# A change to a kernel

A Trainium2 kernel in Tile for eight cores. Each change is traced through the code before it is run; then its result is given, and at the end why.

## The inputs

From the reference program:

~~~python
kernel_name = 'mk_flamingo_gated_d1_seqx_r4_3bbf6c'
~~~

The reference program's inputs, by name, type and shape, before any split over the cores:

~~~text
x: bfloat16 [16, 256, 256]
ctx_1024: bfloat16 [16, 256, 256]
g_xattn: bfloat16 [1]
g_ffn: bfloat16 [1]
L0_xattn_Wq: bfloat16 [256, 256]
L0_xattn_bq: bfloat16 [256]
L0_xattn_Wk: bfloat16 [256, 256]
L0_xattn_bk: bfloat16 [256]
L0_xattn_Wv: bfloat16 [256, 256]
L0_xattn_bv: bfloat16 [256]
L0_xattn_Wo: bfloat16 [256, 256]
L0_xattn_bo: bfloat16 [256]
L0_ffn_w_router: bfloat16 [256, 8]
L0_ffn_w1: bfloat16 [8, 256, 512]
L0_ffn_w3: bfloat16 [8, 256, 512]
L0_ffn_w2: bfloat16 [8, 512, 256]
L0_ffn_ws1: bfloat16 [256, 512]
L0_ffn_ws3: bfloat16 [256, 512]
L0_ffn_ws2: bfloat16 [512, 256]
~~~

## The kernel

This version passes the check below.

~~~python
import math
from contextlib import nullcontext
from concourse import mybir
import concourse.bass as bass
from concourse.replica_groups import get_cc_xor_peer_info
dt = mybir.dt
AF = mybir.ActivationFunctionType
ALU = mybir.AluOpType
AX = mybir.AxisListType
BF, F32 = dt.bfloat16, dt.float32
WIDTH = ((128,) * 8, (128, 112, 96, 88, 80, 72, 64, 56))
START = [[sum(row[:i]) for i in range(9)] for row in WIDTH]
UNSAFE_SQ = (4.0 * 60.0) ** 2
NTANH = 2
WARM = {"w0": (6, 512)}
COLD = (0, 1, 2, 3, 4, 5, 6, 7, 8, 14)
ENG = {'H00': 'v', 'H01': 'a', 'H02': 'a', 'H03': 'a', 'H04': 'v', 'H05': 'a', 'H06': 'a', 'H07': 'a', 'H10': 'a', 'H11': 'a', 'H12': 'a', 'H13': 'v', 'H14': 'a', 'H15': 'v', 'H16': 'a', 'H17': 'a', 'Wk': 'a', 'Wq': 'a', 'Wv': 'v', 'ct0': 'a', 'ct1': 'a', 'ga00': 'aa', 'ga01': 'aa', 'ga10': 'aa', 'ga11': 'aa', 'gt00': 'a', 'gt01': 'a', 'gt10': 'a', 'gt11': 'a', 'kp00': 'a', 'kp01': 'a', 'kp10': 'a', 'kp11': 'v', 'pc0': 'v', 'pc1': 'v', 'pc2': 'v', 'pc3': 'v', 'qp00h0': 'a', 'qp00h1': 'a', 'qp01h0': 'v', 'qp01h1': 'v', 'qp1h0': 'v', 'qp1h1': 'a', 'xt00': 'v', 'xt01': 'v', 'xt1': 'v'}
ORDER = """
w0* ct0* xl00* Wk* Wq* xt00* bias* kp00* Wv* qp00h0* S0* kp01* qp00h1* S1* ct1* xl01* vp0* S2* xt01* PV0* kp10* S3* qp01h0* PV1* kp11* qp01h1* S4* PV2* vp1* S5* PV3* nm0* gates* xr00* Wo* S6* PV4* pa0* xl10* xl11* S7* PV5* pb0* xr01* xr10* xr11* xt1* PV6* qp1h0* qp1h1* bounds* S8* PV7* nm1* pc0* S9* PV8* pa1* S10* PV9* pb1* S11* PV10* pc1* S12* PV11* nm2* rt0* sg00* S13* PV12* pa2* gb00* S14* PV13* pb2* sg01* gb01* fl0* S15* PV14* pc2* ga00* PV15* nm3* ga01* sh0* pa3* G00* pb3* gs0* gt00* G01* H00* pc3* rt1* so1* ft* gt01* G02* H01* C00* gb10* fl1* G03* H02* C01* G04* gb11* H03* C02* G05* H04* C03* ga10* G06* H05* C04* ga11* G07* H06* C05* gs1* sg10* H07* C06* sg11* C07* FIN0 gt10* sh1* gt11* G10* G11* H10* G12* H11* C10* G13* H12* C11* G14* H13* C12* G15* H14* C13* G16* H15* C14* G17* H16* C15* H17* C16* C17*
"""
def input_shard_spec():
    ax = ("core_a", "core_b", "hbm")
    return {"x": (ax, None, None), "ctx_1024": (ax, None, None)}
def kernel(tc, ins, outs):
    nc = tc.nc
    x, ctx, out = ins["x"], ins["ctx_1024"], outs[0]
    w = {k[3:]: v for k, v in ins.items() if k.startswith("L0_")}
    with (
        tc.sbuf_pool(name="cst", bufs=1) as C,
        tc.sbuf_pool(name="wk", bufs=3) as W,
        tc.sbuf_pool(name="wr", bufs=1) as WR,
        tc.sbuf_pool(name="ws", bufs=5) as WS,
        tc.psum_pool(name="ps2", bufs=2) as P2,
        tc.psum_pool(name="ps3", bufs=3) as P3,
        tc.psum_pool(name="ps1", bufs=1) as P1,
    ):
        ones = C.tile([128, 128], BF, name="ones")
        nc.vector.memset(ones[:], 1.0)
        zrow = C.tile([128, 512], BF, name="zrow")
        nc.vector.memset(zrow[:], 0.0)
        ident = C.tile([128, 128], BF, name="ident")
        nc.gpsimd.affine_select(out=ident[:], in_=ones[:], compare_op=ALU.is_equal, fill=0.0, base=0,
                                pattern=[[-1, 128]], channel_multiplier=1)
        mhalf = C.tile([128, 2], F32, name="mhalf")
        nc.vector.memset(mhalf[:], -0.5)
        wn = {nm: C.tile([128, 2, 256], BF, name=nm + "_n") for nm in ("Wk", "Wq", "Wv", "Wo")}
        x_sb = C.tile([128, 2, 2, 256], BF, name="x_sb")
        c_sb = C.tile([128, 2, 2, 256], BF, name="c_sb")
        def ldw(eng, nm):
            eng.dma_start(out=wn[nm][:], in_=w["xattn_" + nm][:, :].rearrange("(t p) d -> p t d", p=128))
        def ldc(eng, b):
            eng.dma_start(out=c_sb[:, b], in_=ctx[b].rearrange("(t p) d -> p t d", p=128))
        def ldx(eng, g):
            eng.dma_start(out=x_sb[:, g], in_=x[:, g * 128:(g + 1) * 128, :].rearrange("b p d -> p b d"))
        bqr = C.tile([1, 256], BF, name="bqr")
        bvb = C.tile([128, 256], BF, name="bvb")
        bob = C.tile([128, 256], BF, name="bob")
        gx = C.tile([128, 2], BF, name="gx")
        wr = C.tile([128, 2, 8], BF, name="wr")
        ldx(nc.sync, 0)
        ldc(nc.scalar, 0)
        ldw(nc.sync, "Wk")
        ldw(nc.scalar, "Wq")
        warm = C.tile([128, 2], F32, name="warm")
        nc.scalar.activation(warm[:], mhalf[:], AF.Exp)
        nc.sync.dma_start(out=bqr[:], in_=w["xattn_bq"][None, :])
        ldw(nc.sync, "Wv")
        nc.sync.dma_start(out=bvb[:], in_=w["xattn_bv"][None, :].to_broadcast([128, 256]))
        ldc(nc.sync, 1)
        ldx(nc.sync, 1)
        nc.sync.dma_start(out=gx[:, 0:1], in_=ins["g_xattn"][None, :].to_broadcast([128, 1]))
        nc.sync.dma_start(out=gx[:, 1:2], in_=ins["g_ffn"][None, :].to_broadcast([128, 1]))
        ldw(nc.sync, "Wo")
        nc.sync.dma_start(out=bob[:], in_=w["xattn_bo"][None, :].to_broadcast([128, 256]))
        nc.sync.dma_start(out=wr[:], in_=w["ffn_w_router"][:, :].rearrange("(k p) e -> p k e", p=128))
        w1 = C.tile([128, 9, 2, 512], BF, name="w1")
        w3 = C.tile([128, 9, 2, 512], BF, name="w3")
        w2 = C.tile([128, 9, 4, 256], BF, name="w2")
        ws1, ws3, ws2 = w1[:, 8], w3[:, 8], w2[:, 8]
        nc.sync.dma_start(out=ws1, in_=w["ffn_ws1"][:, :].rearrange("(k p) h -> p k h", p=128))
        nc.sync.dma_start(out=ws3, in_=w["ffn_ws3"][:, :].rearrange("(k p) h -> p k h", p=128))
        nc.sync.dma_start(out=ws2, in_=w["ffn_ws2"][:, :].rearrange("(k p) d -> p k d", p=128))
        for e in range(8):
            nc.sync.dma_start(out=w1[:, e], in_=w["ffn_w1"][e].rearrange("(k p) h -> p k h", p=128))
            nc.sync.dma_start(out=w3[:, e], in_=w["ffn_w3"][e].rearrange("(k p) h -> p k h", p=128))
            nc.sync.dma_start(out=w2[:, e], in_=w["ffn_w2"][e].rearrange("(k p) d -> p k d", p=128))
        pm = P1.tile([128, 512], F32, name="pm", tag="o")
        def warm_pe(n, cols=512):
            for _ in range(n):
                nc.tensor.matmul(pm[:, 0:cols], ones[:], zrow[:, 0:cols], start=True, stop=True)
        V = C.tile([128, 2, 2, 16, 17], BF, name="V")
        nc.gpsimd.memset(V[:, :, :, :, 16:17], 1.0)
        hb = C.tile([128, 8], BF, name="hb")
        with nc.allow_low_precision("sums of zeros and a single one"):
            nc.vector.tensor_reduce(hb[:], ident[:].rearrange("p (j d) -> p j d", d=16), axis=AX.X, op=ALU.add)
        mcol = C.tile([128, 2], F32, name="mcol")
        nc.vector.tensor_reduce(mcol[:], hb[:].rearrange("p (i r) -> p r i", r=2), axis=AX.X, op=ALU.add)
        ltri = C.tile([128, 128], BF, name="ltri")
        nc.gpsimd.affine_select(out=ltri[:], in_=ones[:], compare_op=ALU.is_gt, fill=0.0, base=0,
                                pattern=[[1, 128]], channel_multiplier=-1)
        iota1 = C.tile([128, 128], BF, name="iota1")
        nc.gpsimd.iota(iota1[:], pattern=[[1, 128]], base=1, channel_multiplier=0, allow_small_or_imprecise_dtypes=True)
        bcol = C.tile([128, 2], F32, name="bcol")
        tg = C.tile([128, 2], F32, name="tg")
        rare = []
        def wk():
            return WR if rare else W
        def pmt(shape, dtype, name):
            if not rare:
                return P3.tile(shape, dtype, name=name, tag="m")
            flat = rare[0][:, 0:math.prod(shape[1:])]
            if len(shape) == 2:
                return flat
            return flat.rearrange("p (a b) -> p a b", a=shape[1])
        def tr(dst, src):
            if rare:
                nc.tensor.matmul(dst, src, ident[:], start=True, stop=True)
            else:
                nc.tensor.transpose(dst, src, ident[:])
        def copy(eng, dst, src):
            if eng == "a":
                nc.scalar.copy(dst, src)
            else:
                nc.vector.tensor_copy(dst, src)
        tbo = C.tile([128, 256], F32, name="tbo")
        tg3 = C.tile([128, 3], F32, name="tg3")
        wT = {nm: C.tile([128, 2, 256], BF, name=nm + "_T") for nm in wn}
        wkT, wqT, wvT, woT = (wT[nm] for nm in ("Wk", "Wq", "Wv", "Wo"))
        def warm(n, cols):
            warm_pe(n, cols)
            yield
        def wtrans(nm, eng):
            pt = pmt([128, 2, 2, 128], BF, name="pt")
            for k in range(2):
                for r in range(2):
                    tr(pt[:, k, r, :], wn[nm][:, r, k * 128:(k + 1) * 128])
            yield
            src = pt[:].rearrange("p k r f -> p k (r f)")
            if nm == "Wo":
                nc.vector.tensor_scalar(woT[:], src, tg[:, 0:1], None, ALU.mult)
            else:
                copy(eng, wT[nm][:], src)
            yield
        def ctrans(b, eng):
            pt = pmt([128, 2, 2, 128], BF, name="pt")
            for t in range(2):
                for k in range(2):
                    tr(pt[:, k, t, :], c_sb[:, b, t, k * 128:(k + 1) * 128])
            yield
            copy(eng, cT[:, b], pt[:].rearrange("p k r f -> p k (r f)"))
            yield
        def bias():
            for h in range(2):
                nc.tensor.matmul(pm[:, h:h + 1], bqr[:, h * 128:(h + 1) * 128], ones[0:1, 0:1], start=True, stop=True)
            yield
            nc.vector.tensor_copy(bcol[:], pm[:, 0:2])
            yield
        def gates():
            nc.scalar.activation(tg[:], gx[:], AF.Tanh)
            yield
            for i, s in enumerate((1.0 / 3.0, 1.0 / 6.0, 2.0 / 3.0)):
                nc.gpsimd.tensor_scalar(tg3[:, i:i + 1], tg[:, 1:2], s, None, ALU.mult)
            yield
            nc.gpsimd.tensor_scalar(tbo[:], bob[:], tg[:, 0:1], None, ALU.mult)
            yield
        def resid(g, b):
            nc.gpsimd.tensor_tensor(xb[:, g, b, :], tbo[:], x_sb[:, g, b, :], ALU.add)
            yield
        def layernorm(src, dst):
            st = wk().tile([128, 6], F32, name="st", tag="st")
            mv = wk().tile([128, 2], F32, name="mv", tag="mv", bufs=4)
            nc.vector.bn_stats(st[:], src)
            nc.vector.bn_aggr(mv[:], st[:])
            ve = wk().tile([128, 1], F32, name="ve", tag="ve")
            nc.vector.tensor_scalar(ve[:], mv[:, 1:2], 1e-5, None, ALU.add)
            yield
            rs = wk().tile([128, 1], F32, name="rs", tag="rs", bufs=4)
            nc.gpsimd.tensor_tensor(rs[:], ve[:], mhalf[:, 0:1], ALU.pow)
            yield
            nc.vector.tensor_scalar(dst, src, mv[:, 0:1], rs[:], ALU.subtract, ALU.mult)
            yield
        def xln(g, b):
            yield from layernorm(x_sb[:, g, b], xn[:, g, b])
        kT = C.tile([128, 2, 2, 256], BF, name="kT")
        qr = C.tile([128, 2, 2, 256], BF, name="qr")
        qT = C.tile([128, 2, 2, 2, 2, 128], BF, name="qT")
        xn = C.tile([128, 2, 2, 256], BF, name="xn")
        cT = C.tile([128, 2, 2, 256], BF, name="cT")
        xnT = C.tile([128, 2, 2, 256], BF, name="xnT")
        def kproj(b, h, eng):
            pp = pmt([128, 256], F32, name="pp")
            for k in range(2):
                nc.tensor.matmul(pp[:], wkT[:, k, h * 128:(h + 1) * 128], cT[:, b, k, :], start=k == 0, stop=k == 1)
            yield
            copy(eng, kT[:, b, h], pp[:])
            yield
        def vproj(b):
            pp = pmt([128, 2, 256], F32, name="pp")
            for t in range(2):
                for k in range(2):
                    nc.tensor.matmul(pp[:, t, :], cT[:, b, k, t * 128:(t + 1) * 128], wvT[:, k, :], start=k == 0, stop=k == 1)
            yield
            for t in range(2):
                nc.vector.tensor_tensor(V[:, b, t, :, 0:16], pp[:, t].rearrange("p (h d) -> p h d", d=16),
                                        bvb[:].rearrange("p (h d) -> p h d", d=16), ALU.add)
                yield
        def xtrans(g, bs, eng):
            n = len(bs)
            pt = pmt([128, 2, n * 128], BF, name="pt")
            for i, b in enumerate(bs):
                for k in range(2):
                    tr(pt[:, k, i * 128:(i + 1) * 128], xn[:, g, b, k * 128:(k + 1) * 128])
            yield
            copy(eng, xnT[:, g, :, bs[0] * 128:(bs[0] + n) * 128], pt[:])
            yield
        def qproj(g, bs, h, eng):
            n = len(bs) * 128
            cols = slice(bs[0] * 128, bs[0] * 128 + n)
            pp = pmt([128, n], F32, name="pp")
            for k in range(2):
                nc.tensor.matmul(pp[:], wqT[:, k, h * 128:(h + 1) * 128], xnT[:, g, k, cols], start=k == 0, stop=k == 1)
            yield
            if eng == "a":
                nc.scalar.activation(qr[:, g, h, cols], pp[:], AF.Identity, bias=bcol[:, h:h + 1])
            else:
                nc.vector.tensor_scalar(qr[:, g, h, cols], pp[:], bcol[:, h:h + 1], None, ALU.add)
            yield
            for par in range(2):
                nc.vector.tensor_scalar(qT[:, g, par, h].rearrange("p b t -> p (b t)")[:, cols], qr[:, g, h, cols],
                                        mcol[:, par:par + 1], None, ALU.mult)
            yield
        x2 = C.tile([128, 2, 2, 256], F32, name="x2")
        xb = C.tile([128, 2, 2, 256], F32, name="xb")
        xn2 = C.tile([128, 2, 2, 256], BF, name="xn2")
        xn2T = C.tile([128, 2, 2, 256], BF, name="xn2T")
        pos, pTs = {}, {}
        def S(j, keep_warm):
            g, b, h, ip = j // 8, (j // 4) % 2, (j // 2) % 2, 2 * (j % 2)
            ps = P2.tile([128, 2, 2, 2, 128], F32, name="ps", tag="s")
            if keep_warm:
                nc.tensor.matmul(ps[:, 0].rearrange("p a b c -> p (a b c)"), ones[:], zrow[:], start=True, stop=True)
            for kc in range(2):
                for i in range(2):
                    r = 32 * (ip + i)
                    nc.tensor.matmul(ps[:, i, kc], kT[r:r + 32, b, h, kc * 128:(kc + 1) * 128],
                                     qT[r:r + 32, g, :, h, b, :], start=True, stop=True)
            yield
            pT = wk().tile([128, 2, 2, 2, 128], BF, name="pT", tag="pT", bufs=4)
            nc.scalar.activation(pT[:], ps[:], AF.Exp, scale=0.25)
            pTs[j] = pT
            yield
        def PV(j):
            b, h, ip = (j // 4) % 2, (j // 2) % 2, 2 * (j % 2)
            if j // 4 not in pos:
                pos[j // 4] = P1.tile([128, 16, 17], F32, name="po", tag="o")
            po, pT = pos[j // 4], pTs[j]
            for i in range(2):
                for par in range(2):
                    hd = h * 8 + 2 * (ip + i) + par
                    for kc in range(2):
                        nc.tensor.matmul(po[:, hd, :], pT[:, i, kc, par, :], V[:, b, kc, hd, :], start=kc == 0, stop=kc == 1)
            yield
        ons, oTs = {}, {}
        def norm(u):
            po = pos[u]
            rec = wk().tile([128, 16], F32, name="rec", tag="rec")
            nc.vector.reciprocal(rec[:], po[:, :, 16])
            on = wk().tile([128, 256], BF, name="on", tag="on")
            nc.vector.tensor_tensor(on[:].rearrange("p (h d) -> p h d", d=16), po[:, :, 0:16],
                                    rec[:].unsqueeze(2).to_broadcast([128, 16, 16]), ALU.mult)
            ons[u] = on
            yield
        def post1a(u):
            g, b = u // 2, u % 2
            on = ons[u]
            pt = pmt([128, 256], BF, name="pt")
            for k in range(2):
                tr(pt[:, k * 128:(k + 1) * 128], on[:, k * 128:(k + 1) * 128])
            yield
            oT = wk().tile([128, 256], BF, name="oT", tag="oT")
            nc.vector.tensor_copy(oT[:], pt[:])
            oTs[u] = oT
            yield
        def post1b(u):
            g, b = u // 2, u % 2
            oT = oTs[u]
            pw = pmt([128, 256], F32, name="pw")
            for k in range(2):
                nc.tensor.matmul(pw[:], oT[:, k * 128:(k + 1) * 128], woT[:, k, :], start=k == 0, stop=k == 1)
            yield
            nc.vector.tensor_tensor(x2[:, g, b, :], pw[:], xb[:, g, b, :], ALU.add)
            yield from layernorm(x2[:, g, b, :], xn2[:, g, b, :])
        lgs = [C.tile([128, 2, 8], F32, name=f"lg{g}") for g in range(2)]
        def post2(u, eng):
            g, b = u // 2, u % 2
            pt2 = pmt([128, 2, 128], BF, name="pt2")
            for k in range(2):
                tr(pt2[:, k, :], xn2[:, g, b, k * 128:(k + 1) * 128])
            yield
            copy(eng, xn2T[:, g, :, b * 128:(b + 1) * 128], pt2[:])
            yield
            pl = pmt([128, 8], F32, name="pl")
            for k in range(2):
                nc.tensor.matmul(pl[:], xn2T[:, g, k, b * 128:(b + 1) * 128], wr[:, k, :], start=k == 0, stop=k == 1)
            yield
            nc.vector.tensor_copy(lgs[g][:, b, :], pl[:])
            yield
        M = C.tile([128, 2, 2, 8], BF, name="M")
        cwb = C.tile([128, 2, 2, 8], BF, name="cwb")
        rks = [C.tile([128, 2, 8], F32, name=f"rk{g}") for g in range(2)]
        cw2 = C.tile([128, 2, 9], F32, name="cw2")
        onr = C.tile([128, 2, 256], BF, name="onr")
        csort = C.tile([128, 2, 8], F32, name="csort")
        ctop = C.tile([128, 2, 8], F32, name="ctop")
        which = C.tile([128, 2, 8, 8], F32, name="which")
        eidx = C.tile([1, 2, 8], dt.int32, name="eidx")
        efl = C.tile([128, 2, 8], F32, name="efl")
        rss = C.tile([128, 2, 2, 8], F32, name="rss")
        cws = C.tile([128, 2, 2, 8], BF, name="cws")
        width = C.tile([128, 2, 8], F32, name="width")
        nc.gpsimd.memset(width[:, 0], WIDTH[0][0] + 0.75)
        for i in range(8):
            nc.gpsimd.memset(width[:, 1, i:i + 1], WIDTH[1][i] + 0.75)
        etab = C.tile([128, 9], F32, name="etab")
        turns = C.tile([1, 1], dt.int32, name="turns")
        code = C.tile([1, 2], dt.int32, name="code")
        codes = [None, None]
        frac = C.tile([128, 9], F32, name="frac")
        nc.gpsimd.iota(frac[:], pattern=[[1, 9]], base=0, channel_multiplier=0, allow_small_or_imprecise_dtypes=True)
        unsafe = C.tile([1, 1], F32, name="unsafe")
        def bounds():
            sqk = C.tile([128, 2, 2, 256], BF, name="sqk")
            sqq = C.tile([128, 2, 2, 256], BF, name="sqq")
            for b in range(2):
                nc.gpsimd.tensor_tensor(sqk[:, b], kT[:, b], kT[:, b], ALU.mult)
                yield
            for g in range(2):
                nc.gpsimd.tensor_tensor(sqq[:, g], qr[:, g], qr[:, g], ALU.mult)
                yield
            pb = pmt([128, 2, 8, 8], F32, name="pb")
            for i, sq in enumerate((sqk, sqq)):
                for j in range(8):
                    nc.tensor.matmul(pb[:, i, j, :], sq[:, j // 4, (j // 2) % 2, (j % 2) * 128:(j % 2 + 1) * 128], hb[:], start=True, stop=True)
            yield
            mk = wk().tile([128, 2], BF, name="mk", tag="mk")
            nc.vector.tensor_reduce(mk[:], pb[:].rearrange("p i j h -> p i (j h)"), axis=AX.X, op=ALU.max)
            yield
            pk = pmt([1, 2, 128], F32, name="pk")
            for i in range(2):
                nc.tensor.matmul(pk[:, i, :], mk[:, i:i + 1], ident[:], start=True, stop=True)
            yield
            kk = wk().tile([1, 2], F32, name="kk", tag="kk")
            nc.vector.tensor_reduce(kk[:], pk[:], axis=AX.X, op=ALU.max)
            nc.vector.tensor_scalar(unsafe[:], kk[:, 0:1], kk[:, 1:2], UNSAFE_SQ, ALU.mult, ALU.is_gt)
            nc.vector.tensor_scalar(unsafe[:], unsafe[:], 16.0, None, ALU.mult)
            yield
        def order(g):
            nc.vector.max(ctop[:, g], csort[:, g])
            nc.vector.tensor_tensor(which[:, g], csort[:, g].unsqueeze(1).to_broadcast([128, 8, 8]),
                                    ctop[:, g].unsqueeze(2).to_broadcast([128, 8, 8]), ALU.is_equal)
            by = which[:, g].unsqueeze(1).to_broadcast([128, 2, 8, 8])
            tmp = wk().tile([128, 2, 8, 8], F32, name="tmp", tag="tmp", bufs=1)
            nc.vector.tensor_tensor(tmp[:], rks[g][:].unsqueeze(2).to_broadcast([128, 2, 8, 8]), by, ALU.mult)
            nc.vector.tensor_reduce(rss[:, g], tmp[:], axis=AX.X, op=ALU.add)
            yield
            tmp = wk().tile([128, 2, 8, 8], F32, name="tmp", tag="tmp", bufs=1)
            nc.vector.tensor_tensor(tmp[:, 0], which[:, g], frac[:, 0:8].unsqueeze(1).to_broadcast([128, 8, 8]), ALU.mult)
            nc.vector.tensor_reduce(efl[:, g], tmp[:, 0], axis=AX.X, op=ALU.add)
            nc.vector.tensor_copy(eidx[:, g], efl[0:1, g])
            yield
            tmp = wk().tile([128, 2, 8, 8], F32, name="tmp", tag="tmp", bufs=1)
            nc.vector.tensor_tensor(tmp[:], cwb[:, g].unsqueeze(2).to_broadcast([128, 2, 8, 8]),
                                    which[:, g].unsqueeze(1).to_broadcast([128, 2, 8, 8]), ALU.mult)
            with nc.allow_low_precision("one nonzero term"):
                nc.vector.tensor_reduce(cws[:, g], tmp[:], axis=AX.X, op=ALU.add)
            yield
        every = [[C.tile([128, 8, 256], BF, name=f"every{g}{b}") for b in range(2)] for g in range(2)]
        def flags(g):
            for half in every[g]:
                nc.gpsimd.memset(half[:], 0.0)
            yield
            cf = wk().tile([1, 8], F32, name="cf", tag="cf")
            nc.vector.tensor_tensor(cf[:], (ctop if g else csort)[0:1, g], width[0:1, g], ALU.is_gt)
            if g:
                nc.vector.scalar_tensor_tensor(cf[:], frac[0:1, 0:8], 1.0, cf[:], ALU.add, ALU.mult)
            cs = wk().tile([1, 1], F32, name="cs", tag="cs")
            nc.vector.tensor_reduce(cs[:], cf[:], axis=AX.X, op=ALU.max if g else ALU.add)
            nc.vector.tensor_tensor(cs[:], cs[:], unsafe[:], ALU.add)
            nc.vector.tensor_copy(code[:, g:g + 1], cs[:])
            yield
            codes[g] = nc.values_load(code[0:1, g:g + 1], min_val=0, max_val=24)
            yield
        def run(gen):
            for _ in gen:
                pass
        def overflow(g):
            if g == 0:
                run(order(0))
            nc.vector.tensor_copy(etab[:, 0:8], efl[:, g])
            tmp = wk().tile([128, 2, 8], F32, name="tmp", tag="tmp", bufs=1)
            nc.vector.tensor_tensor(tmp[:], rss[:, g], width[:, g].unsqueeze(1).to_broadcast([128, 2, 8]), ALU.is_gt)
            nc.vector.tensor_tensor(tmp[:], tmp[:], cws[:, g], ALU.mult)
            nc.vector.tensor_scalar(cw2[:, :, 0:8], tmp[:], tg3[:, 2:3], None, ALU.mult)
            nc.vector.tensor_copy(turns[:], code[:, g:g + 1])
        def redo(g, big):
            kf = kT[:].rearrange("p b h t -> p (b h t)")
            vf, of = V[:].rearrange("p b k h d -> p (b k h d)"), onr[:].rearrange("p b d -> p (b d)")
            qf, hbf = qr[:, g].rearrange("p h t -> p (h t)"), wk().tile([128, 8], F32, name="hbf", tag="ex")
            nc.vector.tensor_copy(hbf[:], hb[:])
            with tc.For_i(0, 2) as b:
                ps, pt = rare[0][:, 0:256], rare[0][:, 256:512].rearrange("p (k f) -> p k f", k=2)
                with tc.For_i(0, 2) as h:
                    po = big[:, 0, 0:17]
                    kh = wk().tile([128, 256], BF, name="kh", tag="kh", bufs=1)
                    qh = wk().tile([128, 128], BF, name="qh", tag="qh", bufs=1)
                    vh = wk().tile([128, 2, 136], BF, name="vh", tag="vh", bufs=1)
                    oh = wk().tile([128, 128], F32, name="oh", tag="oh", bufs=1)
                    nc.vector.tensor_copy(kh[:], kf[:, bass.ds(h * 256 + b * 512, 256)])
                    nc.vector.tensor_copy(qh[:], qf[:, bass.ds(h * 256 + b * 128, 128)])
                    for k in range(2):
                        nc.vector.tensor_copy(vh[:, k], vf[:, bass.ds(h * 136 + b * 544 + k * 272, 136)])
                    with tc.For_i(0, 8) as j:
                        q1 = wk().tile([128, 128], BF, name="q1", tag="q1", bufs=1)
                        nc.vector.tensor_scalar(q1[:], qh[:], hbf[:, bass.ds(j, 1)], None, ALU.mult)
                        nc.tensor.matmul(ps, q1[:], kh[:], start=True, stop=True)
                        mx = wk().tile([128, 1], F32, name="mx", tag="mx")
                        nc.vector.tensor_reduce(mx[:], ps, axis=AX.X, op=ALU.max)
                        nc.vector.tensor_scalar(mx[:], mx[:], -0.25, None, ALU.mult)
                        pe = wk().tile([128, 256], BF, name="pe", tag="on")
                        nc.scalar.activation(pe[:], ps, AF.Exp, bias=mx[:], scale=0.25)
                        for k in range(2):
                            tr(pt[:, k], pe[:, k * 128:(k + 1) * 128])
                        pT = wk().tile([128, 2, 128], BF, name="pTr", tag="oT")
                        nc.vector.tensor_copy(pT[:], pt)
                        v1 = wk().tile([128, 2, 17], BF, name="v1", tag="v1", bufs=1)
                        nc.vector.tensor_copy(v1[:], vh[:, :, bass.ds(j * 17, 17)])
                        for k in range(2):
                            nc.tensor.matmul(po, pT[:, k], v1[:, k], start=k == 0, stop=k == 1)
                        rec = wk().tile([128, 1], F32, name="rec", tag="rec")
                        nc.vector.reciprocal(rec[:], po[:, 16:17])
                        nc.vector.tensor_scalar(oh[:, bass.ds(j * 16, 16)], po[:, 0:16], rec[:], None, ALU.mult)
                    nc.vector.tensor_copy(of[:, bass.ds(h * 128 + b * 256, 128)], oh[:])
            for b in range(2):
                u = 2 * g + b
                ons[u] = onr[:, b]
                run(post1a(u))
                run(post1b(u))
                run(post2(u, "v"))
            run(route(g))
            nc.vector.tensor_scalar(cw2[:, :, 0:8], cwb[:, g], tg3[:, 2:3], None, ALU.mult)
            nc.vector.tensor_copy(cw2[:, :, 8:9], tg3[:, 0:1].unsqueeze(1).to_broadcast([128, 2, 1]))
            nc.vector.tensor_copy(etab[:], frac[:])
            nc.vector.memset(turns[:], 9)
            nc.vector.memset(accs[g][:], 0.0)
        def dense(g, i, big):
            w1f, w3f = (wt[:].rearrange("p e k h -> p (e k h)") for wt in (w1, w3))
            w2f, cwf = w2[:].rearrange("p e c d -> p (e c d)"), cw2[:].rearrange("p t e -> p (t e)")
            py2 = rare[0][:].rearrange("p (t f) -> p t f", t=2)
            eint = wk().tile([1, 1], dt.int32, name="eint", tag="eint")
            nc.vector.tensor_copy(eint[:], etab[0:1, bass.ds(i, 1)])
            e = nc.tensor.value_load(eint[0:1, 0:1], min_val=0, max_val=8)
            hs = wk().tile([128, 4, 256], BF, name="hs", tag="hs", bufs=2)
            for cp in range(2):
                p = big[:].rearrange("p w (c f) -> p w c f", c=2)
                for wi, wf in enumerate((w1f, w3f)):
                    for ci in range(2):
                        c = cp * 2 + ci
                        for k in range(2):
                            nc.tensor.matmul(p[:, wi, ci, :], wf[:, bass.ds(e * 1024 + (k * 512 + c * 128), 128)], xn2T[:, g, k, :],
                                             start=k == 0, stop=k == 1)
                run(act_mul(hs[:, cp * 2:cp * 2 + 2, :], p[:, 0], p[:, 1], [128, 2, 256], False, None))
            for t in range(2):
                py = py2[:, t]
                for c in range(4):
                    nc.tensor.matmul(py, hs[:, c, t * 128:(t + 1) * 128], w2f[:, bass.ds(e * 1024 + c * 256, 256)], start=c == 0, stop=c == 3)
                nc.vector.scalar_tensor_tensor(x2[:, g, t, :], py, cwf[:, bass.ds(i + t * 9, 1)], x2[:, g, t, :], ALU.mult, ALU.add)
        def route(g):
            lg, rk = lgs[g], rks[g]
            m8 = wk().tile([128, 2, 8], F32, name="m8", tag="m8")
            for b in range(2):
                nc.vector.max(m8[:, b, :], lg[:, b, :])
            nc.vector.tensor_tensor(M[:, g], lg[:], m8[:, :, 1:2].to_broadcast([128, 2, 8]), ALU.is_ge)
            df = wk().tile([128, 2, 8], F32, name="df", tag="df")
            nc.vector.tensor_tensor(df[:], lg[:], m8[:, :, 0:1].to_broadcast([128, 2, 8]), ALU.subtract)
            yield
            pr = pmt([128, 3, 8], F32, name="pr")
            nc.tensor.matmul(pr[:, 0, :], ltri[:], M[:, g, 0, :], start=True, stop=True)
            nc.tensor.matmul(pr[:, 1, :], ltri[:], M[:, g, 1, :], start=True, stop=False)
            nc.tensor.matmul(pr[:, 1, :], ones[:], M[:, g, 0, :], start=False, stop=True)
            for b in range(2):
                nc.tensor.matmul(pr[:, 2, :], ones[:], M[:, g, b, :], start=b == 0, stop=b == 1)
            yield
            nc.vector.scalar_tensor_tensor(rk[:], pr[:, 0:2], 1.0, M[:, g], ALU.add, ALU.mult)
            nc.vector.scalar_tensor_tensor(csort[:, g], frac[:, 0:8], 1.0 / 16.0, pr[:, 2], ALU.mult, ALU.add)
            yield
            ex = wk().tile([128, 2, 8], F32, name="ex", tag="ex")
            nc.scalar.activation(ex[:], df[:], AF.Exp)
            yield
            sm = wk().tile([128, 2], F32, name="sm", tag="sm")
            nc.vector.tensor_reduce(sm[:], ex[:], axis=AX.X, op=ALU.add)
            rc = wk().tile([128, 2], F32, name="rc", tag="rc")
            nc.vector.reciprocal(rc[:], sm[:])
            nc.vector.tensor_tensor(ex[:], ex[:], M[:, g], ALU.mult)
            nc.vector.tensor_tensor(cwb[:, g], ex[:], rc[:].unsqueeze(2).to_broadcast([128, 2, 8]), ALU.mult)
            yield
        def act_mul(h_out, p1, p3, shape, tanh_form, scal):
            full, n = [128, shape[1], 512 // shape[1]], shape[2]
            sl = wk().tile(full, BF, name="sl", tag="sl")[:, :, 0:n]
            if tanh_form:
                nc.scalar.activation(sl, p1, AF.Tanh, scale=0.5)
                yield
                u = wk().tile(full, BF, name="u", tag="u")[:, :, 0:n]
                nc.vector.scalar_tensor_tensor(u, sl, 1.0, p1, ALU.add, ALU.mult)
                sl = u
            else:
                nc.scalar.activation(sl, p1, AF.Silu)
                yield
            if scal is None:
                nc.vector.tensor_tensor(h_out, p3, sl, ALU.mult)
            else:
                nc.vector.scalar_tensor_tensor(h_out, p3, scal, sl, ALU.mult, ALU.mult)
            yield
        accs, hss = {}, {}
        def SG1(g, cp, tanh_form):
            if g not in hss:
                hss[g] = wk().tile([128, 4, 256], BF, name="hs", tag="hs", bufs=2)
            hs = hss[g]
            p = P2.tile([128, 2, 2, 256], F32, name="p", tag="s")
            for wi, wt in enumerate((ws1, ws3)):
                for ci in range(2):
                    c = cp * 2 + ci
                    for k in range(2):
                        nc.tensor.matmul(p[:, wi, ci, :], wt[:, k, c * 128:(c + 1) * 128], xn2T[:, g, k, :],
                                         start=k == 0, stop=k == 1)
            yield
            yield from act_mul(hs[:, cp * 2:cp * 2 + 2, :], p[:, 0], p[:, 1], [128, 2, 256], tanh_form, tg3[:, 1:2] if tanh_form else tg3[:, 0:1])
        def SG2(g, acc=None):
            if acc is None:
                acc = (P1 if g else P3).tile([128, 2, 256], F32, name="acc", tag="mo"[g])
                accs[g] = acc
            hs = hss[g]
            for t in range(2):
                for c in range(4):
                    nc.tensor.matmul(acc[:, t, :], hs[:, c, t * 128:(t + 1) * 128], ws2[:, c, :], start=t + c == 0, stop=False,
                                     skip_group_check=True)
            yield
        Gs = [C.tile([128, 2, START[g][7] + 128], BF, name=f"G{g}") for g in range(2)]
        nc.gpsimd.memset(Gs[1][:, :, START[1][8]:], 0.0)
        own = {}
        def fetch():
            for i in range(8):
                e = nc.sync.value_load(eidx[0:1, 1, i:i + 1], min_val=0, max_val=7)
                wx = own[i] = WS.tile([128, 2, 2, 512], BF, name="wx", tag="wx")
                for j, nm in enumerate(("w1", "w3")):
                    nc.sync.dma_start(out=wx[:, j], in_=w["ffn_" + nm][bass.ds(e, 1)].rearrange("o (k p) h -> p (o k) h", p=128))
                yield
        def ranks(g):
            return rss[:, 1] if g else rks[0]
        def weights(g):
            return cws[:, 1] if g else cwb[:, 0]
        GTs = [C.tile([128, 8, 2, 128], BF, name=f"GT{g}") for g in range(2)]
        xgs = [C.tile([128, 2, START[g][8]], BF, name=f"xg{g}") for g in range(2)]
        csls = [C.tile([128, 8], F32, name=f"csl{g}") for g in range(2)]
        def Gbuild(g, hf):
            for e in range(4 * hf, 4 * hf + 4):
                for t in range(2):
                    nc.vector.tensor_scalar(Gs[g][:, t, START[g][e]:START[g][e + 1]], iota1[:, 0:WIDTH[g][e]], ranks(g)[:, t, e:e + 1], None, ALU.is_equal)
                yield
        def gather(g, hf, eng):
            px = P2.tile([128, 2, 512], F32, name="px", tag="s")
            lo, hi = START[g][4 * hf], START[g][4 * hf + 4]
            for k in range(2):
                for t in range(2):
                    nc.tensor.matmul(px[:, k, 0:hi - lo], xn2[:, g, t, k * 128:(k + 1) * 128], Gs[g][:, t, lo:hi], start=t == 0, stop=t == 1)
            yield
            for k in range(2):
                copy(eng[k], xgs[g][:, k, lo:hi], px[:, k, 0:hi - lo])
                yield
        def gslot(g, ntanh):
            pc = pmt([128, 8], F32, name="pc")
            for e in range(8):
                for t in range(2):
                    nc.tensor.matmul(pc[:, e:e + 1], Gs[g][:, t, START[g][e]:START[g][e] + 128], weights(g)[:, t, e:e + 1], start=t == 0, stop=t == 1)
            yield
            if ntanh:
                nc.vector.tensor_scalar(csls[g][:, 0:ntanh], pc[:, 0:ntanh], tg3[:, 0:1], None, ALU.mult)
            nc.vector.tensor_scalar(csls[g][:, ntanh:8], pc[:, ntanh:8], tg3[:, 2:3], None, ALU.mult)
            yield
        def gtrans(g, hf, eng):
            pg = pmt([128, 4, 2, 128], BF, name="pg")
            for e in range(4):
                for t in range(2):
                    tr(pg[:, e, t, :], Gs[g][:, t, START[g][4 * hf + e]:START[g][4 * hf + e] + 128])
            yield
            copy(eng, GTs[g][:, 4 * hf:4 * hf + 4], pg[:])
            yield
        hts, yss = {}, {}
        def G1(g, i, tanh_form):
            n, lo = WIDTH[g][i], START[g][i]
            p = P2.tile([128, 2, 4, 128], F32, name="p", tag="s")
            for wi, wt in enumerate((own[i][:, 0], own[i][:, 1]) if g else (w1[:, i], w3[:, i])):
                for c in range(4):
                    for k in range(2):
                        nc.tensor.matmul(p[:, wi, c, 0:n], wt[:, k, c * 128:(c + 1) * 128],
                                         xgs[g][:, k, lo:lo + n], start=k == 0, stop=k == 1)
            yield
            h = wk().tile([128, 4, 128], BF, name="h", tag="h")[:, :, 0:n]
            hts[g, i] = h
            yield from act_mul(h, p[:, 0, :, 0:n], p[:, 1, :, 0:n], [128, 4, n], tanh_form, None)
        def G2(g, i, eng):
            h, n, e = hts[g, i], WIDTH[g][i], i
            w2f = w2[:].rearrange("p e c d -> p (e c d)")
            if g:
                e = nc.tensor.value_load(eidx[0:1, 1, i:i + 1], min_val=0, max_val=7)
            py = pmt([128, 256], F32, name="py")
            for c in range(4):
                nc.tensor.matmul(py[0:n], h[:, c, :], w2f[:, bass.ds(e * 1024 + c * 256, 256)], start=c == 0, stop=c == 3)
            yield
            ys = wk().tile([128, 256], BF, name="ys", tag="ys")
            if eng == "a":
                nc.scalar.mul(ys[0:n], py[0:n], csls[g][0:n, i:i + 1])
            else:
                nc.vector.tensor_scalar(ys[0:n], py[0:n], csls[g][0:n, i:i + 1], None, ALU.mult)
            yss[g, i] = ys
            yield
        def SC(g, i):
            n = WIDTH[g][i]
            for t in range(2):
                nc.tensor.matmul(accs[g][:, t, :], GTs[g][0:n, i, t, :], yss[g, i][0:n], start=False, stop=i == 7 and t == 1, skip_group_check=True)
            yield
        mine = C.tile([128, 2, 2, 256], BF, name="mine")
        def finish(g):
            def total():
                for b in range(2):
                    nc.vector.tensor_tensor(mine[:, g, b], accs[g][:, b], x2[:, g, b], ALU.add)
            total()
            with tc.If(codes[g] > 0):
                rare.append(P3.tile([128, 512], F32, name="rare", tag="m"))
                big = P2.tile([128, 2, 512], F32, name="big", tag="s")
                with tc.If(codes[g] > 15) as c:
                    redo(g, big)
                with c.Else():
                    overflow(g)
                n = nc.values_load(turns[0:1, 0:1], min_val=1, max_val=9)
                with tc.For_i(0, n) as i:
                    dense(g, i, big)
                total()
            rare.clear()
        def send(g, cc):
            pieces = [(b, slice(64 * h, 64 * h + 64), cc.sems[4 * g + 2 * b + h]) for b in range(2) for h in range(2)]
            for arm in tc.SwitchCoreId([mybir.EngineType.Pool], n=128):
                r = arm.logical % 8
                to = get_cc_xor_peer_info(arm.logical, r)
                for b, rows, sem in pieces:
                    cc.remote_dma(every[g][b][rows, r, :], mine[rows, g, b], remote_sem=sem, pid=to.peer_pid,
                                  routing_id=to.peer_routing_id, dma_engine_mask=to.peer_dma_mask)
                if r == 0:
                    inc = sum(get_cc_xor_peer_info(arm.logical + q, q).peer_dma_mask.bit_count() for q in range(8))
                    for b, rows, sem in pieces:
                        cc.wait_inc(sem, inc, acquire=[every[g][b][rows]])
            for b, rows, sem in pieces:
                dst = out[:, g * 128:(g + 1) * 128, :].rearrange("(r b) p d -> b p r d", b=2)[b]
                nc.sync.dma_start(out=dst[rows], in_=every[g][b][rows])
        NT = NTANH
        steps = {}
        def add(name, gen, *args):
            steps[name] = gen(*args)
        E = ENG
        for n, (k, c) in WARM.items():
            add(n, warm, k, c)
        for nm in wn:
            add(nm, wtrans, nm, E.get(nm, "v"))
        add("bias", bias)
        add("gates", gates)
        add("bounds", bounds)
        for b in range(2):
            add(f"ct{b}", ctrans, b, E.get(f"ct{b}", "v"))
            add(f"vp{b}", vproj, b)
            for h in range(2):
                add(f"kp{b}{h}", kproj, b, h, E.get(f"kp{b}{h}", "v"))
        for g in range(2):
            for b in range(2):
                add(f"xr{g}{b}", resid, g, b)
                add(f"xl{g}{b}", xln, g, b)
        for nm, g, bs in (("00", 0, (0,)), ("01", 0, (1,)), ("1", 1, (0, 1))):
            add("xt" + nm, xtrans, g, bs, E.get("xt" + nm, "v"))
            for h in range(2):
                add(f"qp{nm}h{h}", qproj, g, bs, h, E.get(f"qp{nm}h{h}", "v"))
        for j in range(16):
            add(f"S{j}", S, j, j not in COLD)
            add(f"PV{j}", PV, j)
        for u in range(4):
            add(f"nm{u}", norm, u)
            add(f"pa{u}", post1a, u)
            add(f"pb{u}", post1b, u)
            add(f"pc{u}", post2, u, E.get(f"pc{u}", "v"))
        for g in range(2):
            nt = NT if g == 0 else 0
            add(f"rt{g}", route, g)
            if g:
                add("so1", order, 1)
                add("ft", fetch)
            add(f"fl{g}", flags, g)
            for hf in range(2):
                add(f"sg{g}{hf}", SG1, g, hf, g == 0)
                add(f"gb{g}{hf}", Gbuild, g, hf)
                add(f"ga{g}{hf}", gather, g, hf, E.get(f"ga{g}{hf}", "av"))
                add(f"gt{g}{hf}", gtrans, g, hf, E.get(f"gt{g}{hf}", "v"))
            add(f"sh{g}", SG2, g)
            add(f"gs{g}", gslot, g, nt)
            for e in range(8):
                add(f"G{g}{e}", G1, g, e, e < nt)
                add(f"H{g}{e}", G2, g, e, E.get(f"H{g}{e}", "a"))
                add(f"C{g}{e}", SC, g, e)
        first, last = ORDER.split("FIN0")
        def part(g, names):
            with nullcontext():
                for name in names.split():
                    for _ in steps[name[:-1]]:
                        pass
            finish(g)
        part(0, first)
        with tc.collective(replica_groups=[list(range(8))], shared_outs=[h[:] for pair in every for h in pair], sems=8) as cc:
            send(0, cc)
            part(1, last)
            send(1, cc)
~~~

## The check

Each version is built for the chip and then run in the instruction-level simulator with its race detector on. The run must end, and the outputs must be finite and agree with the reference within bounds. A version can fail by a data race, a semaphore race, a deadlock, NaN or inf, wrong values, a read of memory that it has not written, or a refusal by the build. The simulator fills memory that was never written with NaN and refuses most reads of bytes that still belong to an earlier tile. Tile gives a tile its slot at its first write; tiles of one tag take their slots in the order in which the code first writes them, while other ready work may be reordered; a deadlock over slots is found when the kernel is built.

## Change 1, to the kernel above

~~~diff
--- before.py
+++ after.py
@@ -1,5 +1,4 @@
 import math
-from contextlib import nullcontext
 from concourse import mybir
 import concourse.bass as bass
 from concourse.replica_groups import get_cc_xor_peer_info
@@ -13,10 +12,22 @@
 UNSAFE_SQ = (4.0 * 60.0) ** 2
 NTANH = 2
 WARM = {"w0": (6, 512)}
-COLD = (0, 1, 2, 3, 4, 5, 6, 7, 8, 14)
-ENG = {'H00': 'v', 'H01': 'a', 'H02': 'a', 'H03': 'a', 'H04': 'v', 'H05': 'a', 'H06': 'a', 'H07': 'a', 'H10': 'a', 'H11': 'a', 'H12': 'a', 'H13': 'v', 'H14': 'a', 'H15': 'v', 'H16': 'a', 'H17': 'a', 'Wk': 'a', 'Wq': 'a', 'Wv': 'v', 'ct0': 'a', 'ct1': 'a', 'ga00': 'aa', 'ga01': 'aa', 'ga10': 'aa', 'ga11': 'aa', 'gt00': 'a', 'gt01': 'a', 'gt10': 'a', 'gt11': 'a', 'kp00': 'a', 'kp01': 'a', 'kp10': 'a', 'kp11': 'v', 'pc0': 'v', 'pc1': 'v', 'pc2': 'v', 'pc3': 'v', 'qp00h0': 'a', 'qp00h1': 'a', 'qp01h0': 'v', 'qp01h1': 'v', 'qp1h0': 'v', 'qp1h1': 'a', 'xt00': 'v', 'xt01': 'v', 'xt1': 'v'}
+COLD = (0, 1, 2, 3, 4, 5, 6, 7, 9, 15)
+ENG = {'H00': 'v', 'H01': 'a', 'H02': 'a', 'H03': 'v', 'H04': 'v', 'H05': 'a', 'H06': 'v', 'H07': 'a', 'H10': 'a', 'H11': 'a', 'H12': 'v', 'H13': 'v', 'H14': 'v', 'H15': 'a', 'H16': 'v', 'H17': 'a', 'Wk': 'a', 'Wq': 'a', 'Wv': 'a', 'ct0': 'a', 'ct1': 'v', 'ga00': 'aa', 'ga01': 'aa', 'ga10': 'aa', 'ga11': 'aa', 'gt00': 'a', 'gt01': 'a', 'gt10': 'a', 'gt11': 'a', 'kp00': 'a', 'kp01': 'a', 'kp10': 'v', 'kp11': 'v', 'pc0': 'v', 'pc1': 'a', 'pc2': 'a', 'pc3': 'v', 'qp00h0': 'a', 'qp00h1': 'v', 'qp01h0': 'v', 'qp01h1': 'v', 'qp1h0': 'v', 'qp1h1': 'v', 'xt00': 'a', 'xt01': 'v', 'xt1': 'v'}
 ORDER = """
-w0* ct0* xl00* Wk* Wq* xt00* bias* kp00* Wv* qp00h0* S0* kp01* qp00h1* S1* ct1* xl01* vp0* S2* xt01* PV0* kp10* S3* qp01h0* PV1* kp11* qp01h1* S4* PV2* vp1* S5* PV3* nm0* gates* xr00* Wo* S6* PV4* pa0* xl10* xl11* S7* PV5* pb0* xr01* xr10* xr11* xt1* PV6* qp1h0* qp1h1* bounds* S8* PV7* nm1* pc0* S9* PV8* pa1* S10* PV9* pb1* S11* PV10* pc1* S12* PV11* nm2* rt0* sg00* S13* PV12* pa2* gb00* S14* PV13* pb2* sg01* gb01* fl0* S15* PV14* pc2* ga00* PV15* nm3* ga01* sh0* pa3* G00* pb3* gs0* gt00* G01* H00* pc3* rt1* so1* ft* gt01* G02* H01* C00* gb10* fl1* G03* H02* C01* G04* gb11* H03* C02* G05* H04* C03* ga10* G06* H05* C04* ga11* G07* H06* C05* gs1* sg10* H07* C06* sg11* C07* FIN0 gt10* sh1* gt11* G10* G11* H10* G12* H11* C10* G13* H12* C11* G14* H13* C12* G15* H14* C13* G16* H15* C14* G17* H16* C15* H17* C16* C17*
+w0 xl00 Wk xl01 ct0 bias bias Wk Wq xl00 ct0 ct1 xl00 xt00 ct1 Wq xt00 Wv gates Wv xl01 qp00h1 xl11 kp01 qp00h0 kp01 fl1
+qp00h1 qp00h1 xl10 kp00 S3 qp00h0 kp00 kp10 S2 xl01 vp0 xt01 S3 kp10 gates qp00h0 xl11 S2 vp0 kp11 S0 S0 xt01 gates vp0
+qp01h0 kp11 qp01h0 S1 qp01h1 qp01h0 xl11 PV3 qp01h1 qp01h1 xl10 vp1 S5 xl10 PV0 vp1 S1 S6 xt1 S5 vp1 xt1 PV1 PV2 S4
+qp1h0 xr11 nm0 S6 bounds Wo S7 S4 bounds qp1h0 qp1h1 qp1h0 Wo PV5 PV6 S9 qp1h1 pa0 PV4 S7 PV7 S8 xr01 pa0 nm1 S9 pb0
+bounds pa1 PV9 xr00 qp1h1 S10 pa1 S8 bounds pb1 S10 xr10 S11 pb0 pb1 pb0 PV8 pb1 S11 bounds pb0 pb1 S13 PV10 S14 pc0
+PV11 bounds pc1 S13 S12 pc0 pc1 pc0 nm2 pc1 pc0 pc1 bounds rt0 S14 pa2 rt0 S15 pa2 S12 rt0 gb00 gb01 sg01 gb00 S15 gb01
+gb00 PV14 PV12 sg00 pb2 gb01 sg01 gb00 gt00 PV15 sg00 PV13 sg01 rt0 gb01 sg00 ga00 gt00 fl0 gt01 pb2 ga00 nm3 ga01 ga00
+ga01 G01 ft pa3 ga01 rt0 G00 G01 pa3 G01 pb3 gt01 G00 pb2 gs0 G02 ft bounds sh0 gs0 G00 G02 H01 G03 pb3 G02 H01 H00 G03
+pb2 pb3 G07 pb3 H00 G03 pc3 ft G07 H02 H02 pc3 pc2 G04 pc2 pc3 fl0 G07 pc2 G04 G05 ft pc3 pc2 C00 fl0 ft rt1 rt1 H03 G05
+G04 rt1 C01 G06 H04 so1 gb10 so1 rt1 G05 H04 G06 C02 H03 sg10 gb10 H07 gb10 H05 gb10 sg10 G06 C03 gb11 sg10 H05 rt1 C04
+so1 ga10 H07 gb11 sg11 ga10 H06 gt10 gb11 ga10 G11 sg11 C05 H06 gb11 C06 G11 sg11 gs1 ga11 gt10 fl1 G11 C07 G13 gs1 ga11
+ga11 G13 H11 G10 FIN0 G13 G14 ft G10 gt11 G14 ft H13 fl1 gt11 G10 G14 G15 G12 H10 H13 G12 H10 sh1 G12 C10 G15 ft G16 H12
+H11 G15 G16 C11 G17 H12 H14 G17 C12 G16 H14 G17 H15 H15 C13 C14 H16 H17 H16 H17 C15 C16 C17
 """
 def input_shard_spec():
     ax = ("core_a", "core_b", "hbm")
@@ -646,8 +657,10 @@
                     dense(g, i, big)
                 total()
             rare.clear()
+        def pieces_of(g, cc):
+            return [(b, slice(64 * h, 64 * h + 64), cc.sems[4 * g + 2 * b + h]) for b in range(2) for h in range(2)]
         def send(g, cc):
-            pieces = [(b, slice(64 * h, 64 * h + 64), cc.sems[4 * g + 2 * b + h]) for b in range(2) for h in range(2)]
+            pieces = pieces_of(g, cc)
             for arm in tc.SwitchCoreId([mybir.EngineType.Pool], n=128):
                 r = arm.logical % 8
                 to = get_cc_xor_peer_info(arm.logical, r)
@@ -658,7 +671,8 @@
                     inc = sum(get_cc_xor_peer_info(arm.logical + q, q).peer_dma_mask.bit_count() for q in range(8))
                     for b, rows, sem in pieces:
                         cc.wait_inc(sem, inc, acquire=[every[g][b][rows]])
-            for b, rows, sem in pieces:
+        def store(g, cc):
+            for b, rows, sem in pieces_of(g, cc):
                 dst = out[:, g * 128:(g + 1) * 128, :].rearrange("(r b) p d -> b p r d", b=2)[b]
                 nc.sync.dma_start(out=dst[rows], in_=every[g][b][rows])
         NT = NTANH
@@ -714,13 +728,14 @@
                 add(f"C{g}{e}", SC, g, e)
         first, last = ORDER.split("FIN0")
         def part(g, names):
-            with nullcontext():
+            with tc.manual_schedule():
                 for name in names.split():
-                    for _ in steps[name[:-1]]:
-                        pass
+                    next(steps[name])
             finish(g)
         part(0, first)
         with tc.collective(replica_groups=[list(range(8))], shared_outs=[h[:] for pair in every for h in pair], sems=8) as cc:
             send(0, cc)
             part(1, last)
+            store(0, cc)
             send(1, cc)
+            store(1, cc)
~~~

### Trace

1. The hunks in order.
 - The `nullcontext` import goes.
 - `COLD` changes to `(0..7, 9, 15)`. It selects which `S` tiles (PSUM tag `s`, 2 slots) get a dummy warming matmul.
 - `ENG` moves some PSUM evacuations between ScalarE and VectorE.
 - `ORDER` loses the `*` suffix. Each token is now one generator segment. This touches tags `m` (3 slots), `s` (2), `o` (1), `pT` (4), `wx` (5), and `eidx`, `rss`, `cws`, `xgs`.
 - `send` is split into `pieces_of`, `send` and `store`, on `cc.sems` and `every`.
 - `part` uses `tc.manual_schedule()` and `next(steps[name])`.
 - The tail adds `store(0, cc)` after part 1 and `store(1, cc)` at the end.

2. `COLD`. The warming matmul writes `ps[:, 0]` with zeros before the real matmuls write every `ps[:, i, kc]` with `start=True`. Presence or absence changes no final value. Closed.

3. `ENG`. `copy` reads PSUM from ScalarE or VectorE; both may read PSUM, and the destinations are SBUF. `qp00h1` on `v` takes `tensor_scalar(... bcol ..., ALU.add)`, the same sum as the Identity activation. `bias bias` precedes it, so `bcol` is written. Closed.

4. Segment counts: does any `next` run off its generator? `S` yields 2 and `S3` appears twice. `qproj` yields 3 and `qp00h1` appears three times. `bounds` yields 2+2+1+1+1+1 = 8 and appears 8 times, the last before the second `fl0`, which reads `unsafe`. `rt1` yields 5 and appears 5 times. `fetch` has its `yield` inside `for i in range(8)`, so 8, and `ft` appears 8 times: five before `FIN0` and three after. No overrun among these.

5. Slots of tag `m` under the fixed order. Start: `Wk`+, `ct0`+, `Wk`-, `Wq`+, `ct0`-, `ct1`+, `xt00`+ makes 3 live, then `ct1`-, `Wq`-, `xt00`- makes 0. Middle: `bounds` (7th segment) takes `pk`, then `pa2`+, `rt0`+ is 3, then `pa2`-, `rt0`- is 1. Later `pb2`+, `gt00`+ is 3; `gt00`-, `gt01`+ is 3; `pb2`-, `pa3`+ is 3; `pa3`-, `pb3`+ is 3; `gt01`-, `gs0`+ is 3; the last `bounds` frees one and `sh0` takes it for `acc`. Never 4 over this stretch.

6. Tags `s`, `o`, `wx`. For `s`: `S3`, `S2` open, both close, then `S0` opens; later `S7`, `S9` open, `S7` closes before `S8` opens; `ga00` closes before `G01` opens beside `ga01`. For `o`: group 0 runs `PV3 PV0 PV1 PV2` then `nm0`, before `PV5` opens group 1; `nm3` precedes `sh1`. For `wx`: five `ft` take five slots; the sixth comes after `G10` has issued its first segment, which is the only reader of `own[0]`. No slot cycle appears in these.

7. Data order of the reshuffled steps: is any read traced before its writer?
 - `S3` needs `kT[:, 0, 1]` and `qT` for h=1: `kp01` twice and `qp00h1` three times come before. `PV3` follows the third `vp0`.
 - `xt1` follows three `xl10` and three `xl11`.
 - `so1` first segment reads `csort[:, 1]` and `rks[1]`, written by the third `rt1`: `G04 rt1 C01 G06 H04 so1`. Good. The third `so1` reads `cwb[:, 1]`, written by the fifth `rt1`: `H05 rt1 C04 so1`. Good.
 - `gb10` reads `rss[:, 1]`, written by the first `so1`: `so1 gb10`. Good.

8. `ft` itself. Its segment i runs `e = nc.sync.value_load(eidx[0:1, 1, i:i + 1], min_val=0, max_val=7)` and then DMAs `w["ffn_" + nm][bass.ds(e, 1)]` into `own[i]`. Who writes `eidx`? Only `nc.vector.tensor_copy(eidx[:, g], efl[0:1, g])`, in the second segment of `order(g)`. `order(0)` runs only inside `overflow(0)`, traced in `finish(0)` after part 0. `order(1)` is `so1`.
 The order places `ft` thus: 1st in `ga01 G01 ft pa3`, 2nd in `gs0 G02 ft bounds`, 3rd in `pc3 ft G07`, 4th in `G05 ft pc3`, 5th in `fl0 ft rt1 rt1`. The first `so1` comes only after the third `rt1`. So segments i = 0 to 4 are all traced before any write to `eidx`; even `route(1)` has not started, since the fifth `ft` stands directly before the first `rt1`.

9. Could anything still put the write first? The old order had `rt1* so1* ft*`, so the loads were traced after the copy. Now the loads are traced first, so a dependency tracker sees write-after-read: the later `tensor_copy` must wait for the loads, never the reverse. No memset of `eidx` exists in the printed code. The tile `eidx` has no earlier write of any kind, so the first `value_load` takes never-written bytes. The fill is not an index from 0 to 7 by design, and even a lucky value would load weights unrelated to the sorted experts, while `G2` later uses the right `eidx` for `w2`.

10. Remaining hunk: `send` and `store`. `cc.wait_inc(sem, inc, acquire=[every[g][b][rows]])` stays in `send`; the output DMA reads `every[g][b][rows]` later. The acquire names the same tile rows, so the deferred read is ordered behind it. `every[1]` is cleared by the first `fl1`, now on the first line, before the collective. `store(0)` reads `every[0]`, which part 1 does not write. Nothing fails here.

11. Weighing. The slot counts and the rest of the order traced hold up. The one break is certain on every schedule: five `value_load`s of `eidx[0:1, 1, 0:5]` precede its sole writer. The expected failure is a read of memory never written, met at the first `ft`. A refusal at build time for reading a tile that has no slot yet is a lesser possibility; wrong expert weights would follow only if the read were tolerated.

Verdict before the run: it reads memory that it has not written, or goes out of bounds (chance of passing: 4 in 100).

### Result

The version read memory that it had not written, or went out of bounds.

~~~text
concourse.bass_interp.WorkerFailure: Worker process crashed during simulation: 1 (exit code 1), 2 (exit code 1), 3 (exit code 1), 4 (exit code 1), 5 (exit code 1), 6 (exit code 1), 7 (exit code 1), 8 (exit code 1)
Worker 1 raised RuntimeError: Attempt to read data for sbuf tensor eidx_220 (id: 59) accessed memory that's uninitialized
(The other workers' errors are in this exception's `raised`, and on stderr.)
~~~

## Trying a fix

Step 8 of the trace already found it: the `eidx` of `eidx_220` is read by the five `ft` entries standing before the second `so1`. A repair must place each after that segment, yet before `G11`, the first reader of `own`; only `ORDER` needs changing.

~~~diff
--- before.py
+++ after.py
@@ -23,7 +23,7 @@
 PV11 bounds pc1 S13 S12 pc0 pc1 pc0 nm2 pc1 pc0 pc1 bounds rt0 S14 pa2 rt0 S15 pa2 S12 rt0 gb00 gb01 sg01 gb00 S15 gb01
 gb00 PV14 PV12 sg00 pb2 gb01 sg01 gb00 gt00 PV15 sg00 PV13 sg01 rt0 gb01 sg00 ga00 gt00 fl0 gt01 pb2 ga00 nm3 ga01 ga00
-ga01 G01 ft pa3 ga01 rt0 G00 G01 pa3 G01 pb3 gt01 G00 pb2 gs0 G02 ft bounds sh0 gs0 G00 G02 H01 G03 pb3 G02 H01 H00 G03
-pb2 pb3 G07 pb3 H00 G03 pc3 ft G07 H02 H02 pc3 pc2 G04 pc2 pc3 fl0 G07 pc2 G04 G05 ft pc3 pc2 C00 fl0 ft rt1 rt1 H03 G05
-G04 rt1 C01 G06 H04 so1 gb10 so1 rt1 G05 H04 G06 C02 H03 sg10 gb10 H07 gb10 H05 gb10 sg10 G06 C03 gb11 sg10 H05 rt1 C04
+ga01 G01 pa3 ga01 rt0 G00 G01 pa3 G01 pb3 gt01 G00 pb2 gs0 G02 bounds sh0 gs0 G00 G02 H01 G03 pb3 G02 H01 H00 G03
+pb2 pb3 G07 pb3 H00 G03 pc3 G07 H02 H02 pc3 pc2 G04 pc2 pc3 fl0 G07 pc2 G04 G05 pc3 pc2 C00 fl0 rt1 rt1 H03 G05
+G04 rt1 C01 G06 H04 so1 gb10 so1 ft ft ft ft ft rt1 G05 H04 G06 C02 H03 sg10 gb10 H07 gb10 H05 gb10 sg10 G06 C03 gb11 sg10 H05 rt1 C04
 so1 ga10 H07 gb11 sg11 ga10 H06 gt10 gb11 ga10 G11 sg11 C05 H06 gb11 C06 G11 sg11 gs1 ga11 gt10 fl1 G11 C07 G13 gs1 ga11
 ga11 G13 H11 G10 FIN0 G13 G14 ft G10 gt11 G14 ft H13 fl1 gt11 G10 G14 G15 G12 H10 H13 G12 H10 sh1 G12 C10 G15 ft G16 H12
~~~

Every index load now follows the `tensor_copy` into `eidx`. The count stays at eight `ft`: five fill the five `wx` slots before `G11`, `G13` and `G10`; the last three keep their places after the first segments of `G10`, `G11` and `G12` respectively. The failing version was built, so its PSUM order had no build-time deadlock, and the move touches no PSUM tile. The main risk is a later fault around the split `send` and `store` that the early crash hid. Chance of passing: 85 in 100.

The patched version passed the check.

The run confirms that moving the five early `ft` is enough for this check; the patched version was not run on a chip. It cures the fault, since each load now follows its writer, and keeps `manual_schedule` and `store`. It gives up only the early fetch. "yet before `G11`" is too strict for the last three of the five: `G11` reads `own[1]`, while `own[4]` is first read by `G14`. No hunk was tested alone.

## Why change 1 failed

The rule comes from the message and the code: SBUF bytes must be written before a `value_load` reads them. Before the change, `rt1* so1* ft*` ran the whole of `order(1)` ahead of every fetch.

A chip would be harmed too (not run). The code lets the loads take whatever the bytes hold. `G1` would multiply by arbitrary `w1` and `w3`, while `G2` takes `w2` through the later, correct `eidx`.

The trace in hindsight. Step 8 decided it, by finding the sole writer of `eidx` and placing all five early `ft` before the first `rt1`. Step 9 turned that into a write-after-read that cannot rescue the load.

The result settles step 11's doubt over a build refusal: the program was built and failed in simulation. The patched version keeps the `manual_schedule` and `store` code and passes, so the other hunks together do no harm in the simulator, though none was run alone. The run showed no second fault.

To carry over. When generator segments are reordered by hand, find for everything that a segment reads (here an index read through `value_load`) the segment that writes it, and check that the writing segment (here the second `so1`) stands before the first reader.
